# A change to a kernel

A Trainium2 kernel in raw Bass. Each change is traced through the code before it is run; then its result is given, and at the end why.

## The inputs

From the reference program:

~~~python
kernel_name = 'mk_gnn_ffn_d1_gnn_r8_4cca5f'
~~~

The reference program's inputs, by name, type and shape:

~~~text
x: float32 [6250, 256]
src: int32 [100000]
dst: int32 [100000]
edge_weight: float32 [100000]
L0_gnn_weight: float32 [32, 256]
L0_gnn_gamma: float32 [256]
L0_gnn_beta: float32 [256]
L0_ffn_W_gat: float32 [256, 16]
L0_ffn_att_src: float32 [4, 4]
L0_ffn_att_dst: float32 [4, 4]
L0_ffn_b_gat: float32 [16]
L0_ffn_ln_gamma: float32 [16]
L0_ffn_ln_beta: float32 [16]
L0_ffn_W1: float32 [4, 256, 512]
L0_ffn_b1: float32 [4, 512]
L0_ffn_W2: float32 [4, 512, 256]
L0_ffn_b2: float32 [4, 256]
L0_ffn_edge_index: int32 [2, 131072]
~~~

## The kernel

This version passes the check below. Parts that the changes do not touch are left out, as marked.

~~~python
import concourse.bass as bass
import concourse.mybir as mybir
from contextlib import ExitStack, contextmanager
P = 128
IDX = [[0, 1, 2, 3, 4, 5, 6, 7], [1, 0, 3, 2, 5, 4, 7, 6], [2, 3, 0, 1, 6, 7, 4, 5], [3, 2, 1, 0, 7, 6, 5, 4],
       [4, 5, 6, 7, 0, 1, 2, 3], [5, 4, 7, 6, 1, 0, 3, 2], [6, 7, 4, 5, 2, 3, 0, 1], [7, 6, 5, 4, 3, 2, 1, 0]]
SIGN = [[1, 1, 1, 1, 1, 1, 1, 1], [1, -1, 1, -1, 1, -1, -1, 1], [1, -1, -1, 1, 1, 1, -1, -1],
        [1, 1, -1, -1, 1, -1, 1, -1], [1, -1, -1, -1, -1, 1, 1, 1], [1, 1, -1, 1, -1, -1, -1, 1],
        [1, 1, 1, -1, -1, 1, -1, -1], [1, -1, 1, 1, -1, -1, 1, -1]]
BIG = 1e30
EPS = 1e-5
class Chain:
    def __init__(self, eng, sem):
        self.eng, self.sem, self.base, self.n, self.turn = eng, sem, 0, 0, None
    def value(self):
        return self.base + self.n if self.turn is None else self.turn + (self.base + self.n)
    def __call__(self, ins):
        self.mark(ins)
        self.wait()
    def mark(self, ins):
        ins.then_inc(self.sem, 1)
        self.n += 1
    def wait(self):
        self.eng.wait_ge(self.sem, self.value())
    @contextmanager
    def loop(self, first, end, per):
        self.base, self.n = self.base + self.n - first * per, 0
        with self.eng.Fori(first, end) as i:
            self.turn = i * per
            yield i
            assert self.n == per, (self.n, per)
        self.base, self.n, self.turn = self.base + end * per, 0, None
def gnn_moe(nc, x, src, dst, edge_weight, gnn_w, gnn_gamma, gnn_beta, w_gat, att_src, att_dst, b_gat,
            ln_gamma, ln_beta, w1, b1, w2, b2, edge_index, out):
    f32, bf16, i32, u32 = mybir.dt.float32, mybir.dt.bfloat16, mybir.dt.int32, mybir.dt.uint32
    ALU, ACT, AX = mybir.AluOpType, mybir.ActivationFunctionType, mybir.AxisListType
    N, D = x.shape
    NT = -(-N // P)
    NP = NT * P
    LAST = N - (NT - 1) * P
    E1 = src.shape[0]
    FULL = E1 // P
    REST = E1 - FULL * P
    ROWB = -(-(FULL + 1 + NT + 1) // P)
    STEPS = FULL + 1 + NT
    HS = 13
    TURNS = 32
    assert TURNS * 2 * HS >= STEPS and (TURNS + 1) * 2 * HS <= ROWB * P
    WW = 4
    assert (NT - 1) % WW == 0
    E2 = edge_index.shape[1]
    RUN = E2 // P
    GT = 4
    HT = 16
    RT = RUN // (2 * HT)
    assert RT == TURNS and RUN % (2 * HT) == 0
    CH = 2 * HT
    NE, FF = w1.shape[0], w1.shape[2]
    H = w_gat.shape[1] // NE
    HE = H * NE
    KD = D // P
    MF = FF // P
    TB = 2 * P
    FT = NP // TB
    assert FT * TB + P == NP and FT < TURNS and FT % 2 == 0
    LOADS = 7
    LN = NT // LOADS
    CT = 3
    LAG = 2
    N0 = CT + 2
    N1 = N0 + (NT - 1) // 2
    W = HE + 2 * H
    LF = H + HE
    SINK = E2
    def dram(name, shape, dt=f32):
        return nc.dram_tensor(name, shape, dt).ap()
# ... lines 77 to 87 left out
    with ctx:
        def sb(name, shape, dt=f32):
            return ctx.enter_context(nc.sbuf_tensor(name, shape, dt))
        def sem(name):
            return ctx.enter_context(nc.semaphore(name))
        regA = sb("regA", [P, NT * D])
        xa = regA[:, :].rearrange("p (n d) -> p n d", n=NT)
        gnn = regA[:, :].rearrange("p (k n) -> p k n", k=KD)
        regB = sb("regB", [P, NT * D])
        acc = regB[:, :].rearrange("p (k n) -> p k n", k=KD)
        x3T = acc
        regC = sb("regC", [P, 2 * HS * (D + P)])
        rows = regC[:, 0:2 * HS * D].rearrange("p (a s d) -> p a s d", a=2, s=HS)
        onehot = regC[:, 2 * HS * D:2 * HS * (D + P)].rearrange("p (a s d) -> p a s d", a=2, s=HS)
        w1s = regC[:, 0:NE * KD * FF].rearrange("p (e k f) -> p e k f", e=NE, k=KD)
        w2s = regC[:, NE * KD * FF:NE * KD * FF + NE * MF * D].rearrange("p (e k f) -> p e k f", e=NE, k=MF)
        iokb = regC[:, 0:ROWB * P].bitcast(i32)
        ham4 = regC[:, ROWB * P:ROWB * P + D]
        st1 = regC[:, 2 * ROWB * P:2 * ROWB * P + NT * 6].rearrange("p (n s) -> p n s", n=NT)
        EX = NE * (KD * FF + MF * D)
        EXB = EX + NE * D
        oltb = regC[:, EXB:EXB + GT * P].bitcast(bf16).rearrange("p (a b c) -> p a b c", a=2, b=GT)
        assert EXB + GT * P <= 2 * HS * (D + P)
        b2s = regC[0:1, EX:EX + NE * D].rearrange("p (e d) -> p e d", e=NE)
        RD = 3 * ROWB * P
        erow = regB[:, 0:RD].rearrange("p (c q e) -> p c q e", c=ROWB, q=3)
        eint = regB[:, RD:2 * RD].bitcast(i32).rearrange("p (c q e) -> p c q e", c=ROWB, q=3)
        strow = regB[:, 2 * RD:3 * RD].rearrange("p (c q e) -> p c q e", c=ROWB, q=3)
        before = regB[:, 3 * RD:3 * RD + ROWB * ROWB * P // 2].bitcast(bf16).rearrange("p (c k) -> p c k", c=ROWB)
        adraw = regA[:, 0:H * RUN].rearrange("p (t h) -> p t h", h=H)
        adst = regA[:, H * RUN:2 * H * RUN].rearrange("p (h t) -> p h t", h=H)
        at = 2 * H * RUN
        yo = regA[:, at:at + 2 * NE * D].rearrange("p (a e d) -> p a e d", a=2, e=NE)
        at += 2 * NE * D
        lc = regA[:, at:at + 2 * CH * W].rearrange("p (a t w) -> p a t w", a=2, t=CH)
        at += 2 * CH * W
        hc = regA[:, at:at + W * CH].rearrange("p (w t) -> p w t", w=W)
        assert at + W * CH <= NT * D
        regE = sb("regE", [P, 4 * ROWB * P + 16])
        stcol = regE[:, 0:RD].rearrange("p (q k) -> p q k", q=3)
        step_src = regE[:, RD:RD + ROWB * P].bitcast(u32)
        xin = regE[:, 0:2 * D].rearrange("p (a d) -> p a d", a=2)
        x2o = regE[:, 2 * D:4 * D].rearrange("p (a d) -> p a d", a=2)
        x3 = regE[:, 4 * D:6 * D].rearrange("p (a d) -> p a d", a=2)
        olt = regE[:, 6 * D:6 * D + 2 * GT * P].rearrange("p (a b c) -> p a b c", a=2, b=GT)
        at = 6 * D + 2 * GT * P
        run4 = regE[:, at:at + GT * GT * NT].rearrange("p (a b c) -> p a b c", a=GT, b=GT)
        at += GT * GT * NT
        ub = regE[:, at:at + GT * P // 2].bitcast(bf16).rearrange("p (a b) -> p a b", a=GT)
        assert at + GT * P // 2 <= 4 * ROWB * P + 16
        icol = regE[:, 0:RUN].bitcast(i32)
        hold = regE[:, RUN:2 * RUN]
# ... lines 140 to 143 left out
        lo = sb("lo", [P, RUN + HT], bf16)
        hi = sb("hi", [P, RUN + HT], bf16)
        ol = sb("ol", [P, 2, HT, P], bf16)
        ohf = sb("ohf", [P, 2 * HT * NT], bf16)
        oh = ohf[:, :].rearrange("p (a b c) -> p a b c", a=2, b=HT)
        olf = ol[:, :, :, :].rearrange("p a b c -> p (a b c)").bitcast(f32)
        hh = olf[:, 0:MF * TB].rearrange("p (m t) -> p m t", m=MF)
        at = MF * TB
# ... lines 152 to 158 left out
        iof = sb("iof", [P, P])
        iob = sb("iob", [P, P], bf16)
# ... lines 161 to 167 left out
        ZC = 148
        ZR = (E2 + NP) * H // P // ZC
# ... lines 170 to 179 left out
        CB = -(-NP // 512)
# ... lines 181 to 190 left out
        jki = sb("jki", [P, ROWB], i32)
        wins = sb("wins", [1, 2 * TURNS, 16], i32)
        idxr = sb("idxr", [P, 2, 16], u32)
        cnt = sb("cnt", [P, NT])
        basef = sb("basef", [P, NT])
        tots = sb("tots", [P, NT])
        totx = sb("totx", [P, NT + 1])
        gm = sb("gm", [P, GT, NT])
        posr = sb("posr", [P, 2, HT], u32)
        payr = sb("payr", [P, 2, HT, 2])
        tt = sb("tt", [P, KD, P])
        xt = sb("xt", [P, KD, P])
        stn = sb("stn", [P, 6])
        mvn = sb("mvn", [P, 2])
        sdn = sb("sdn", [P, 1])
        rsn = sb("rsn", [P, 1])
        nbn = sb("nbn", [P, 1])
        wg = sb("wg", [P, KD, W])
        attb = sb("attb", [P, 2, HE])
        wt = sb("wt", [P, HE])
        tab = sb("tab", [P, NT, W])
        vcol = sb("vcol", [P, 1])
        runp = sb("runp", [P, 4])
        runi = sb("runi", [P, 1], i32)
        posf = sb("posf", [P, GT])
# ... lines 216 to 226 left out
        arow = sb("arow", [P, W])
        grow = sb("grow", [P, 2, HT, W])
        gidx = sb("gidx", [P, 2, HT], u32)
        ham = grow[:, :, :, :].rearrange("p a b c -> p (a b c)")[:, 0:KD * D].rearrange("p (k d) -> p k d", k=KD)
        last = sb("last", [P, W])
        cin = sb("cin", [P, 4, LF])
        cout = sb("cout", [P, 2, LF])
        same = lo[:, 0:RUN]
        nfirst = sb("nfirst", [P, 1])
        fidx = sb("fidx", [P, 1], u32)
# ... lines 237 to 246 left out
        YB = NT * D // ((NE + 1) * D)
        YR = YB + 2 * HS * (D + P) // ((NE + 1) * D)
        PARTS = ((0, NT // 4 * 2), (NT // 4 * 2, NT))
        def gate(n):
            return f4[1][:, n * NE:(n + 1) * NE]
        diag = regE[:, 0:2 * NE * P].rearrange("p (a e c) -> p a e c", a=2, e=NE)
        def ring(b):
            reg, k = (regB, b) if b < YB else (regC, b - YB)
            return reg[:, k * (NE + 1) * D:(k + 1) * (NE + 1) * D].rearrange("p (e d) -> p e d", e=NE + 1)
        bank = [ctx.enter_context(nc.psum_tensor(f"bank{i}", [P, 512], f32)) for i in range(8)]
        def slot(s):
            return bank[s % 7][:, 0:D]
        SB = HS - 7
# ... lines 260 to 262 left out
        s_gat = sem("s_gat")
        s_par = sem("s_par")
        s_cst = sem("s_cst")
        s_cstv = sem("s_cstv")
        s_mv1, s_sd1, s_rs1, s_x1, s_x1d = sem("s_mv1"), sem("s_sd1"), sem("s_rs1"), sem("s_x1"), sem("s_x1d")
        s_rows, s_rowsd, s_bef, s_ik, s_iku, s_strow, s_dl, s_tr, s_win, s_wind = [
            sem(n) for n in ("s_rows", "s_rowsd", "s_bef", "s_ik", "s_iku", "s_strow", "s_dl", "s_tr", "s_win", "s_wind")]
        s_v = sem("s_v")
        s_idx, s_oh, s_hist, s_sel, s_step, s_acc = [sem(n) for n in ("s_idx", "s_oh", "s_hist", "s_sel", "s_step", "s_acc")]
        s_row = [sem("s_row0"), sem("s_row1")]
        s_zero, s_adz = sem("s_zero"), sem("s_adz")
# ... lines 274 to 283 left out
        s_wexp, s_noded, s_seidx, s_ads, s_srt, s_k0, s_arow, s_adr = [
            sem(n) for n in ("s_wexp", "s_noded", "s_seidx", "s_ads", "s_srt", "s_k0", "s_arow", "s_adr")]
        s_gidx = sem("s_gidx")
        s_grow = [sem("s_grow0"), sem("s_grow1")]
        s_sc, s_ww, s_lc = sem("s_sc"), sem("s_ww"), sem("s_lc")
        s_lcd = [sem("s_lcd0"), sem("s_lcd1")]
        s_up, s_hh, s_dn, s_yo = sem("s_up"), sem("s_hh"), sem("s_dn"), sem("s_yo")
        s_yd = [sem("s_yd0"), sem("s_yd1")]
        s_cin, s_ctr, s_ce, s_cx, s_cb, s_cbt, s_fidx, s_frow, s_fe, s_fx, s_fst, s_fixed = [
            sem(n) for n in ("s_cin", "s_ctr", "s_ce", "s_cx", "s_cb", "s_cbt", "s_fidx", "s_frow", "s_fe", "s_fx",
                             "s_fst", "s_fixed")]
        s_esum = [sem("s_esum0"), sem("s_esum1")]
        s_dis, s_uns, s_gnn = sem("s_dis"), sem("s_uns"), sem("s_gnn")
        s_uidx, s_urow, s_usel, s_uprod, s_uv = [sem(n) for n in ("s_uidx", "s_urow", "s_usel", "s_uprod", "s_uv")]
        s_tt, s_begun, s_begun_v = [sem(n) for n in ("s_tt", "s_begun", "s_begun_v")]
        s_ma, s_mx, s_sqv, s_sqa = sem("s_ma"), sem("s_mx"), sem("s_sqv"), sem("s_sqa")
        s_yl = [sem(f"s_yl{i}") for i in range(YR)]
        s_cmb, s_cmbp, s_gate, s_diag, s_sum = [sem(n) for n in ("s_cmb", "s_cmbp", "s_gate", "s_diag", "s_sum")]
        OB = 4
        s_out = [sem(f"s_out{i}") for i in range(OB)]
        def each(ap, n):
            return ap.unsqueeze(2).to_broadcast([ap.shape[0], ap.shape[1], n])
        def every(ap, n):
            return ap.unsqueeze(1).to_broadcast([ap.shape[0], n, ap.shape[1]])
        block = ctx.enter_context(nc.Block())
        @block.sync
        def _(sp):
            sp.sem_inc(s_hist, 2)
            sp.sem_inc(s_hh, MF)
            sp.sem_inc(s_yo, 2)
# ... lines 314 to 324 left out
            with nc.allow_non_contiguous_dma(reason="short parameter vectors"):
# ... lines 326 to 331 left out
                FN = (E1 - 1) // P
# ... lines 333 to 344 left out
                for g in range(4):
                    sp.dma_start(ham4[32 * g:32 * g + 32, :], gnn_w[:, :]).then_inc(s_par, 16)
                sp.dma_start(gam[:, :], gnn_gamma.rearrange("(m p) -> p m", p=P)).then_inc(s_par, 16)
                sp.dma_start(bet[:, :], gnn_beta.rearrange("(m p) -> p m", p=P)).then_inc(s_par, 16)
                sp.dma_start(wg[:, :, 0:HE], w_gat.rearrange("(k p) f -> p k f", p=P)).then_inc(s_par, 16)
                for q, a in ((0, att_src), (1, att_dst)):
                    sp.dma_start(attb[:, q, :], a.rearrange("h e -> (h e)").partition_broadcast(P)).then_inc(s_par, 16)
                for q, a in ((0, b_gat), (1, ln_gamma), (2, ln_beta)):
                    sp.dma_start(gatp[:, q, :], a.partition_broadcast(P)).then_inc(s_par, 16)
                for e in range(NE):
                    sp.dma_start(b1s[:, e, :], b1[e, :].rearrange("(m p) -> p m", p=P)).then_inc(s_par, 16)
            sp.wait_ge(s_rows, 1)
            sp.dma_start(rows_d.rearrange("(c p) w -> p c w", p=P), erow[:, :, :, :].rearrange("p c q e -> p c (q e)")).then_inc(s_rowsd, 16)
            for c in range(LOADS):
                sp.wait_ge(s_x1, c + 1)
# ... lines 360 to 364 left out
            sp.wait_ge(s_wind, 16)
            sp.dma_start(wins[:, :, 0:HS], win_d[0:2 * TURNS * HS].rearrange("(o a s) -> o a s", o=1, s=HS)).then_inc(s_wind, 16)
            sp.wait_ge(s_zero, 2)
            sp.dma_start(adst_d.rearrange("(p q t) h -> p q (t h)", p=P, q=ZR), every(zero[:, :], ZR)).then_inc(s_adz, 16)
            sp.dma_start(sorted_d.rearrange("(p q t) w -> p q (t w)", p=P, q=HT), every(zero[:, 0:P], HT)).then_inc(s_adz, 16)
            sp.dma_start(sums_d[SINK:SINK + 1, :], sinkrow[:, :]).then_inc(s_adz, 16)
            sp.wait_ge(s_gnn, 1)
            for e in range(NE):
                sp.dma_start(w1s[:, e, :, :], w1[e].rearrange("(k p) f -> p k f", p=P)).then_inc(s_wexp, 16)
                sp.dma_start(w2s[:, e, :, :], w2[e].rearrange("(k p) f -> p k f", p=P)).then_inc(s_wexp, 16)
            sp.dma_start(b2s, b2.rearrange("(a e) d -> a e d", a=1)).then_inc(s_wexp, 16)
            def load_x(n, hf, rows_n=P):
                sp.wait_ge(s_px, n + 1)
                sp.dma_start(xin[0:rows_n, hf, :], x[bass.ds(n * P, rows_n), :]).then_inc(s_xin[hf], 16)
            def store_x2(n, hf):
                sp.wait_ge(s_x2, n + 1)
                sp.dma_start(x2_d[bass.ds(n * P, P), :], x2o[:, hf, :]).then_inc(s_x2d[hf], 16)
            with sp.Fori(0, (NT - 1) // 2) as i:
                load_x(i * 2, 0)
# ... lines 384 to 398 left out
            def store_y(t):
                for a in range(2):
                    sp.wait_ge(s_yo, t * (2 * NE) + (2 * NE + 1 + a))
                    sp.dma_start(y_d[bass.ds(t * TB + a * P, P), :, :], yo[:, a, :, :]).then_inc(s_yd[a], 16)
            for t in range(LAG):
                store_y(t)
            sp.wait_ge(s_ads, 16 * NT)
            sp.dma_start(adraw, adst_d[0:E2, :].rearrange("(p t) h -> p t h", p=P)).then_inc(s_adr, 16)
            def store_sums(t, hf):
                sp.wait_ge(s_lc, t + 1)
                sp.dma_start(sums_d[0:E2, :].rearrange("(p t) w -> p t w", p=P)[:, bass.ds(t * CH, CH), :],
                             lc[:, hf, :, :]).then_inc(s_lcd[hf], 16)
            AHEAD = 4
# ... lines 412 to 427 left out
            def store_out(k):
                m = P if k < NT - 1 else LAST
                sp.wait_ge(s_cmbp if k % 2 else s_cmb, k // 2 + 1)
                sp.dma_start(out[k * P:k * P + m, :], ring(k % YR)[0:m, NE, :]).then_inc(s_out[k % OB], 16)
            LEAD = 4
# ... lines 433 to 447 left out
        def _(pool):
# ... lines 449 to 459 left out
            pool.wait_ge(s_iku, 1)
            pool.wait_ge(s_rowsd, 16)
            for c in range(ROWB):
                pool.indirect_dma_start(strow[:, c, :, :].rearrange("p q e -> p (q e)"), None, rows_d,
                                        bass.IndirectOffsetOnAxis(ap=iku[:, c:c + 1], axis=0)).then_inc(s_strow, 16)
            pool.wait_ge(s_x1d, 16 * LOADS)
            with pool.Fori(0, TURNS) as i:
                for hf in range(2):
                    pool.wait_ge(s_idx, i * 2 + (hf + 1))
                    pool.sem_inc(s_begun, 1)
                    for s in range(HS):
                        pool.indirect_dma_start(rows[:, hf, s, :], None, x1_d,
                                                bass.IndirectOffsetOnAxis(ap=idxr[:, hf, s:s + 1], axis=0)
                                                ).then_inc(s_row[hf], 16)
            pool.wait_ge(s_uns, 1)
            uns = pool.value_load(unsorted[0:1, 0:1], min_val=0, max_val=1)
            with pool.If(uns > 0):
                with pool.Fori(0, FULL + 1) as k:
                    pool.wait_ge(s_uidx, k + 1)
                    pool.sem_inc(s_begun, 1)
                    pool.indirect_dma_start(rows[:, 0, 0, :], None, x1_d,
                                            bass.IndirectOffsetOnAxis(ap=idxr[:, 0, 0:1], axis=0)).then_inc(s_urow, 16)
            pool.wait_ge(s_adz, 16 * 3)
            with pool.Fori(0, RT) as i:
                for hf in range(2):
                    for g in range(HT // GT):
                        pool.wait_ge(s_pos, i * (2 * HT // GT) + (hf * (HT // GT) + g + 1))
                        pool.sem_inc(s_begun, 1)
                        for t in range(g * GT, (g + 1) * GT):
                            pool.indirect_dma_start(sorted_d, bass.IndirectOffsetOnAxis(ap=posr[:, hf, t:t + 1], axis=0),
                                                    payr[:, hf, t, :], None, bounds_check=E2 - 1,
                                                    oob_is_err=False).then_inc(s_scat[hf], 16)
            pool.wait_ge(s_tab, NT)
            pool.wait_ge(s_seidx, 1)
# ... lines 494 to 503 left out
            with pool.Fori(0, RT) as i:
                for hf in range(2):
                    pool.wait_ge(s_gidx, i * 2 + (hf + 1))
                    pool.sem_inc(s_begun, 1)
                    with pool.If(run > i * CH + hf * HT):
                        for t in range(HT):
                            pool.indirect_dma_start(grow[:, hf, t, :], None, node_d,
                                                    bass.IndirectOffsetOnAxis(ap=gidx[:, hf, t:t + 1], axis=0)
                                                    ).then_inc(s_grow[hf], 16)
# ... lines 513 to 524 left out
        def _(act):
            act.wait_ge(s_cstv, 1)
            for c in range(LOADS + 1):
                if c < LOADS:
                    part = slice(c * LN, (c + 1) * LN)
                    act.wait_ge(s_mv1, c + 1)
                    act.activation(sd1[:, part], mv1[:, part, 1], ACT.Sqrt, bias=eps[:, :], scale=1.0).then_inc(s_sd1, 1)
                if c:
                    act.wait_ge(s_rs1, c)
                    for n in range((c - 1) * LN, c * LN):
                        ins = act.activation(xa[:, n, :], xa[:, n, :], ACT.Identity, bias=nb1[:, n:n + 1], scale=rs1[:, n:n + 1])
                    ins.then_inc(s_x1, 1)
            def olt_copy(g, par, tp):
                act.wait_ge(s_trp, g + 1)
                act.wait_ge(s_g, g + 2)
                one = bank[par][:, :].bitcast(bf16)[:, 0:GT * P]
                act.activation(oltb[:, par, :, :].rearrange("p a b -> p (a b)"), one, ACT.Copy)
                act.activation(olt[:, par, :, :].rearrange("p a b -> p (a b)"), one, ACT.Copy).then_inc(s_olt, 1)
            def rank(G, gi):
                act.wait_ge(s_r, G + 1)
                act.wait_ge(s_g, G + 1)
                act.activation(run4[:, gi, :, :].rearrange("p a b -> p (a b)"), bank[3][:, 0:GT * NT], ACT.Copy).then_inc(s_t, 1)
                olt_copy(G + 1, (gi + 1) % 2, None)
            def next_tanh(n):
                act.activation(tt[:, :, :], gnn[:, :, bass.ds(n * P, P)], ACT.Copy).then_inc(s_tt, 1)
            def node(n, hf, gi, turn, ahead=True):
                if gi == 0 and not (isinstance(n, int) and n == 0):
                    act.wait_ge(s_tabp, n)
                    act.activation(tab[:, bass.ds(n - 1, 1), :].rearrange("p a w -> p (a w)"), bank[7][:, 0:W], ACT.Copy).then_inc(s_tab, 1)
                if gi == 1:
                    act.wait_ge(s_mvn, n + 1)
                    act.activation(sdn[:, :], mvn[:, 1:2], ACT.Sqrt, bias=eps[:, :], scale=1.0).then_inc(s_sdn, 1)
                    act.wait_ge(s_x2d[hf], (turn + 1) * 16)
                    act.activation(x2o[:, hf, :], bank[5][:, 0:D], ACT.Copy).then_inc(s_x2, 1)
                    if ahead:
                        next_tanh(n + 1)
                if gi == 3:
                    act.wait_ge(s_x3t, n + 1)
                    act.activation(xt[:, :, :], bank[6][:, 0:D].rearrange("p (k n) -> p k n", k=KD), ACT.Copy)
                    act.activation(x3T[:, :, bass.ds(n * P, P)], bank[6][:, 0:D].rearrange("p (k n) -> p k n", k=KD),
                                   ACT.Copy).then_inc(s_x3c, 1)
            def gnn_block(b, w=512):
                act.wait_ge(s_bo, b + 1)
                for m in range(KD):
                    ins = act.activation(gnn[:, m, bass.ds(b * 512, w)], bank[5 + m][:, 0:w], ACT.Copy)
                ins.then_inc(s_bc, 1)
            def turn(i, extra):
                for hf in range(2):
                    for gi in range(NG):
# ... lines 574 to 578 left out
                        if extra == "bn" and hf == 1 and gi == 0:
                            act.wait_ge(s_sdb, 1)
                            act.activation(sdb[:, :], mvb[:, :, 1], ACT.Sqrt, bias=eps[:, :], scale=1.0).then_inc(s_sdb, 1)
                        if extra == "tanh":
                            k = hf * NG + gi
                            act.wait_ge(s_bnr, 1)
                            for m in range(KD):
                                part = gnn[:, m, k * (NP // 8):(k + 1) * (NP // 8)]
                                act.activation(part, part, ACT.Tanh, bias=bib[:, m:m + 1], scale=scb[:, m:m + 1]).then_inc(s_tanh, 1)
                        if extra == "nodes":
                            node(i * 2 + (hf - 2 * N0), hf, gi, i - N0)
# ... lines 590 to 593 left out
            NG = HT // GT
# ... lines 595 to 608 left out
            def gelu(i, e, m, T):
                act.wait_ge(s_up, i * (NE * MF) + (e * MF + m + 1))
                act.activation(hh[:, m, 0:T], bank[m][:, 0:T], ACT.Gelu, bias=b1s[:, e, m:m + 1], scale=1.0).then_inc(s_hh, 1)
            def outputs(i, e, halves=2):
                for a in range(halves):
                    act.wait_ge(s_dn, i * (2 * NE) + (halves * e + a + 1))
                    if e == 0:
                        act.wait_ge(s_yd[a], (i + 1) * 16)
                    act.activation(yo[:, a, e, :], bank[4 + a][:, 0:D], ACT.Copy).then_inc(s_yo, 1)
            def experts(i, halves=2):
                T = halves * P
# ... lines 620 to 631 left out
            def exponentials(i):
                act.wait_ge(s_sc, i + 1)
                act.activation(rr[:, :, :], sc2[:, :, :], ACT.Exp)
                act.activation(ww[:, :, :], sc[:, :, :], ACT.Exp).then_inc(s_ww, 1)
# ... lines 636 to 650 left out
            def diagonals(n):
                j = n // 2
                if j >= 2:
                    act.wait_ge(s_sum, j - 1)
                for e in range(NE):
                    ins = act.activation(diag[:, j % 2, e, :], ident[:, :], ACT.Copy, scale=gate(n)[:, e:e + 1])
                ins.then_inc(s_diag, 1)
            def sum_copy(n):
                act.wait_ge(s_sum, n // 2 + 1)
                act.activation(ring(n % YR)[:, NE, :], bank[2 + n // 2 % 2][:, 0:D], ACT.Copy).then_inc(s_cmbp, 1)
            for q, (n0, n1) in enumerate(PARTS):
                hs = slice(n0 * H, n1 * H)
# ... lines 663 to 665 left out
                act.wait_ge(s_sqv, q + 1)
                act.activation(t49[:, 0, n0:n1], t49[:, 0, n0:n1], ACT.Sqrt, bias=eps[:, :], scale=1.0).then_inc(s_sqa, 1)
                act.wait_ge(s_ma, 2 * q + 2)
                act.activation(f4[2][:, hs], f4[2][:, hs], ACT.Exp).then_inc(s_mx, 1)
# ... lines 670 to 677 left out
        def _(dve):
# ... lines 679 to 708 left out
            v(dve.tensor_tensor(strow[:, :, 0, :], eint[:, :, 1, :], eint[:, :, 2, :], ALU.is_gt))
            dve.tensor_reduce(disorder[:, :], strow[:, :, 0, :], AX.XY, ALU.max).then_inc(s_dis, 1)
            def stats(c):
                dve.wait_ge(s_x[c], 16 if c < LOADS - 1 else 32)
                for n in range(c * LN, (c + 1) * LN):
                    ins = dve.bn_stats(st1[:, n, :], xa[:, n, :])
                v(ins)
                for n in range(c * LN, (c + 1) * LN):
                    ins = dve.bn_aggr(mv1[:, n, :], st1[:, n, :])
                ins.then_inc(s_mv1, 1)
            def norms(c):
                part = slice(c * LN, (c + 1) * LN)
                dve.wait_ge(s_sd1, c + 1)
                v(dve.reciprocal(rs1[:, part], sd1[:, part]))
                dve.scalar_tensor_tensor(nb1[:, part], mv1[:, part, 0], -1.0, rs1[:, part], ALU.mult, ALU.mult).then_inc(s_rs1, 1)
            WALK = 3
# ... lines 725 to 729 left out
            v(dve.tensor_scalar(disorder[:, :], bank[0][:, ROWB:ROWB + 1], 1.0, None, ALU.min))
            dve.tensor_copy(unsorted[:, :], disorder[:, :]).then_inc(s_uns, 1)
            v(dve.tensor_tensor(ikf[:, :], pidf[:, :], bank[0][:, 0:ROWB], ALU.subtract))
            v(dve.scalar_tensor_tensor(ikf[:, :], ikf[:, :], disorder[:, :], bank[0][:, 0:ROWB], ALU.mult, ALU.add))
            dve.tensor_copy(iku[:, :], ikf[:, :]).then_inc(s_iku, 1)
            v(dve.tensor_tensor(jkf[:, :], pidf[:, :], ikf[:, :], ALU.subtract))
            v(dve.tensor_scalar(jkf[:, :], jkf[:, :], float(NT - 1), float(P), ALU.min, ALU.mult))
            dve.tensor_copy(jki[:, :], jkf[:, :]).then_inc(s_win, 1)
            for c in range(WALK, LOADS):
                stats(c)
                norms(c - 1)
            norms(LOADS - 1)
            dve.wait_ge(s_strow, 16 * ROWB)
            for c in range(ROWB):
                ins = dve.tensor_scalar(strow[:, c, 1, :], strow[:, c, 1, :], jkf[:, c:c + 1], None, ALU.subtract)
            ins.then_inc(s_dl, 1)
            for q in range(3):
                dve.wait_ge(s_tr, q + 1)
                v.mark(dve.tensor_copy(stcol[:, q, 0:4 * P], bank[1 + 2 * q][:, :]))
                v.mark(dve.tensor_copy(stcol[:, q, 4 * P:ROWB * P], bank[2 + 2 * q][:, 0:(ROWB - 4) * P]))
            v.wait()
            v(dve.tensor_copy(step_src, stcol[:, 0, :]))
            dve.wait_ge(s_gat, 32)
            v.mark(dve.tensor_scalar(pay[:, 0:RUN, 1], sint[:, :], float(N - 1), 0.0, ALU.min, ALU.max))
            v(dve.tensor_scalar(pay[:, 0:RUN, 0], kint[:, :], 0.0, 2.0**33, ALU.is_lt, ALU.mult))
            v(dve.tensor_tensor(pay[:, 0:RUN, 0], pay[:, 0:RUN, 0], kint[:, :], ALU.add))
            v(dve.tensor_scalar(pay[:, 0:RUN, 0], pay[:, 0:RUN, 0], float(N), None, ALU.min))
            v(dve.tensor_copy(kint[:, :], pay[:, 0:RUN, 0]))
            v(dve.tensor_single_scalar(sint[:, :], kint[:, :], P - 1, ALU.bitwise_and))
            v(dve.tensor_copy(lo[:, 0:RUN], sint[:, :]))
            v(dve.tensor_single_scalar(sint[:, :], kint[:, :], 7, ALU.arith_shift_right))
            v(dve.tensor_copy(hi[:, 0:RUN], sint[:, :]))
            dve.wait_ge(s_par, 16 * 16)
            dve.memset(grow[:, :, :, :].rearrange("p a b c -> p (a b c)")[:, KD * D:], 0.0)
            S8 = D // 8
            for q in range(8):
                r = slice(32 * (q % 4), 32 * (q % 4) + 32)
                for p in range(8):
                    j = IDX[p][q]
                    dve.tensor_scalar(ham[r, q // 4, p * S8:(p + 1) * S8], ham4[r, j * S8:(j + 1) * S8],
                                      float(SIGN[p][q]), None, ALU.mult)
            for k in range(KD):
                for q in range(2):
                    v(dve.tensor_tensor(wt[:, :], wg[:, k, 0:HE], attb[:, q, :], ALU.mult))
                    v(dve.tensor_reduce(wg[:, k, HE + q * H:HE + (q + 1) * H], wt[:, :].rearrange("p (h e) -> p h e", h=H),
                                        AX.X, ALU.add))
            v(dve.memset(regB[:, :], 0.0))
            def weighted(k, hf, s):
                return dve.tensor_scalar(onehot[:, hf, s, :], iof[:, :], stcol[:, 1, bass.ds(k, 1)],
                                         stcol[:, 2, bass.ds(k, 1)], ALU.is_equal, ALU.mult)
            for hf in range(2):
                dve.tensor_copy(idxr[:, hf, 0:HS], step_src[:, hf * HS:(hf + 1) * HS]).then_inc(s_idx, 1)
            for hf in range(2):
                for s in range(HS):
                    ins = weighted(hf * HS + s, hf, s)
                ins.then_inc(s_sel, 1)
            regs = [dve.alloc_register(f"win{s}") for s in range(HS)]
            dve.wait_ge(s_wind, 32)
            with dve.Fori(0, TURNS) as i:
                for hf in range(2):
                    dve.wait_ge(s_hist, i * 2 + (hf + 1))
                    at = i * CH + hf * HT
                    dve.tensor_tensor(ol[:, hf, :, :], every(iob[:, :], HT), each(lo[:, bass.ds(at, HT)], P), ALU.is_equal)
                    dve.tensor_tensor(oh[:, hf, :, :], every(iob[:, 0:NT], HT), each(hi[:, bass.ds(at, HT)], NT),
                                      ALU.is_equal).then_inc(s_oh, 1)
                    dve.load(regs, wins[0:1, bass.ds(i * 2 + hf, 1), 0:HS])
                    for s in range(HS):
                        k = i * (2 * HS) + (hf * HS + s)
                        w = dve.snap(regs[s], min_val=0, max_val=(NT - 1) * P)
                        dve.wait_ge(s_step, k + 1)
                        dve.wait_ge(s_acc, k + SB)
                        dve.tensor_tensor(acc[:, :, bass.ds(w, P)], acc[:, :, bass.ds(w, P)],
                                          slot(s).rearrange("p (k n) -> p k n", k=KD), ALU.add).then_inc(s_acc, 1)
                        ins = weighted(k + 2 * HS, hf, s)
                    ins.then_inc(s_sel, 1)
                    dve.tensor_copy(idxr[:, hf, 0:HS], step_src[:, bass.ds((i + 1) * (2 * HS) + hf * HS, HS)]).then_inc(s_idx, 1)
            dve.wait_ge(s_sel, 2 * TURNS + 2)
            dve.wait_ge(s_acc, 2 * HS * TURNS + SB)
            uns = dve.value_load(unsorted[0:1, 0:1], min_val=0, max_val=1)
            with dve.If(uns > 0):
                u = Chain(dve, s_uv)
                wide = onehot[:, 0, 0:WW, :]
                dve.wait_ge(s_idx, 2 * TURNS + 2)
                u(dve.tensor_scalar(dcol[:, 0, :], iof[:, 0:WW], float(-P), float(-P), ALU.mult, ALU.add))
                with u.loop(0, FULL + 1, 1 + (NT - 1) // WW * 5) as k:
                    dve.tensor_copy(idxr[:, 0, 0:1], step_src[:, bass.ds(k, 1)]).then_inc(s_uidx, 1)
                    u(dve.tensor_scalar(dcol[:, 1, :], dcol[:, 0, :], stcol[:, 1, bass.ds(k, 1)], None, ALU.add))
                    for g in range((NT - 1) // WW):
                        u(dve.tensor_tensor(wide, every(iof[:, :], WW), each(dcol[:, 1, :], P), ALU.is_equal))
                        u.mark(dve.tensor_scalar(dcol[:, 1, :], dcol[:, 1, :], float(-WW * P), None, ALU.add))
                        u(dve.tensor_scalar(wide, wide, stcol[:, 2, bass.ds(k, 1)], None, ALU.mult))
                        dve.sem_inc(s_usel, 1)
                        dve.wait_ge(s_uprod, k * ((NT - 1) // WW) + (g + 1))
# ... lines 823 to 826 left out
                    dve.sem_inc(s_begun_v, 1)
            dve.sem_inc(s_gnn, 1)
            dve.wait_ge(s_hist, 2 * TURNS + 2)
            v(dve.tensor_copy(cnt[:, :], bank[7][:, 0:NT]))
            dve.tensor_tensor(vcol[:, :], cnt[:, NT - 1:NT], above[:, LAST:LAST + 1], ALU.mult).then_inc(s_cnt, 1)
# ... lines 832 to 846 left out
            def partition_of(out, pos):
                return dve.tensor_scalar(out, pos, runp[:, 1:2], runp[:, 2:3], ALU.mult, ALU.add)
            def place(out, pos, part):
                return dve.scalar_tensor_tensor(out, part, runp[:, 3:4], pos, ALU.mult, ALU.add)
            def onehots(G, hf, gi):
                g0 = gi * GT
                dve.tensor_tensor(ol[:, hf, g0:g0 + GT, :], every(iob[:, :], GT), each(lo[:, bass.ds(G * GT, GT)], P), ALU.is_equal)
                dve.tensor_tensor(oh[:, hf, g0:g0 + GT, :], every(iob[:, 0:NT], GT), each(hi[:, bass.ds(G * GT, GT)], NT),
                                  ALU.is_equal).then_inc(s_ol, 1)
            for g in range(HT // GT - 1):
                onehots(g, 0, g)
            def gnn_stats(b, w=512):
                dve.wait_ge(s_bc, b + 2)
                for m in range(KD):
                    ins = dve.bn_stats(stb[:, m, bass.ds(b, 1), :].rearrange("p a s -> p (a s)"), gnn[:, m, bass.ds(b * 512, w)])
                ins.then_inc(s_bn, 1)
            NG = HT // GT
            def products(G, hf, gi):
                g0 = gi * GT
                dve.wait_ge(s_g, G + 3)
                dve.tensor_tensor(gm[:, :, :], bank[4][:, 0:GT * NT].rearrange("p (a b) -> p a b", a=GT),
                                  oh[:, hf, g0:g0 + GT, :], ALU.mult).then_inc(s_gm, 1)
            def sums(G, i, hf, gi, meanwhile=None):
                g0 = gi * GT
                dve.wait_ge(s_gm, G + 1)
                v.mark(dve.tensor_reduce(posf[:, :], gm[:, :, :], AX.X, ALU.add))
                if gi == 0 and not (isinstance(i, int) and i == 0):
                    dve.wait_ge(s_scat[hf], i * (16 * HT))
                dve.tensor_copy(payr[:, hf, g0:g0 + GT, :], pay[:, bass.ds(i * CH + (hf * HT + g0), GT), :])
                if meanwhile:
                    meanwhile()
                v.wait()
                v(partition_of(posq[:, :], posf[:, :]))
                place(posr[:, hf, g0:g0 + GT], posf[:, :], posq[:, :]).then_inc(s_pos, 1)
            def rank(i, hf, gi):
                G = i * (2 * NG) + (hf * NG + gi)
# ... lines 883 to 889 left out
                def ahead():
                    onehots(G + (NG - 1), hf if gi == 0 else 1 - hf, (gi - 1) % NG)
# ... lines 892 to 895 left out
            def node(n, hf, gi):
                if gi == 0:
                    dve.wait_ge(s_px, n + 3)
                    v(dve.bn_stats(stn[:, :], bank[5][:, 0:D]))
                    dve.sem_inc(s_begun_v, 1)
                    dve.bn_aggr(mvn[:, :], stn[:, :]).then_inc(s_mvn, 1)
                if gi == 1:
                    dve.wait_ge(s_sdn, n + 1)
                    v(dve.reciprocal(rsn[:, :], sdn[:, :]))
                    dve.wait_ge(s_x2, n + 1)
                    dve.tensor_scalar(x3[:, hf, :], bank[5][:, 0:D], mvn[:, 0:1], rsn[:, :], ALU.subtract, ALU.mult).then_inc(s_x3, 1)
# ... lines 907 to 927 left out
            RG = 2 * 2 * NG
# ... lines 929 to 986 left out
            def chunk(i, j):
                t = i * 2 + j
                for hf in range(2):
# ... lines 990 to 995 left out
                    v(dve.tensor_copy(hc[:, :, hf * HT:(hf + 1) * HT], grow[:, hf, :, :].rearrange("p t w -> p w t")))
                    dve.tensor_copy(gidx[:, hf, :], pay[:, bass.ds((t + 1) * CH + hf * HT, HT), 1]).then_inc(s_gidx, 1)
                tc = bass.ds(t * CH, CH)
                v(dve.tensor_tensor(sc[:, :, :], hc[:, HE:HE + H, :], adst[:, :, tc], ALU.add))
# ... lines 1000 to 1023 left out
            def chunk_or_none(i, j):
                t, before_n = i * 2 + j, v.n
                with dve.If(gathered > t * CH):
                    chunk(i, j)
                with dve.Else():
                    dve.sem_inc(s_v, v.n - before_n)
                    dve.sem_inc(s_gidx, 2)
                    dve.sem_inc(s_sc, 1)
                    dve.sem_inc(s_lc, 1)
# ... lines 1033 to 1071 left out
            def h3(ap):
                return ap.rearrange("p (n h) -> p n h", h=H)
            def he(ap):
                return ap.rearrange("p (n f) -> p n f", f=HE)
            def bc(ap):
                return each(ap, NE)
            def g3(ap):
                return ap.rearrange("p (g e) -> p g e", e=NE)
            def score(q, n0, n1):
                C = n1 - n0
# ... lines 1082 to 1157 left out
        def _(pe):
            pe.wait_ge(s_bef, 1)
            pe.wait_ge(s_cstv, 1)
            for k in range(ROWB):
                for c in range(ROWB):
                    pe.matmul(bank[0][:, k:k + 1], before[:, c, k * P:(k + 1) * P], onesb[:, :], start=c == 0, stop=c == ROWB - 1)
            pe.wait_ge(s_dis, 1)
            pe.wait_ge(s_cst, 1)
            pe.matmul(bank[0][:, ROWB:ROWB + 1], ones[:, :], disorder[:, :], start=True, stop=True).then_inc(s_ik, 1)
            pe.wait_ge(s_dl, 1)
            pe.wait_ge(s_cst, 2)
            for q in range(3):
                for c in range(ROWB):
                    ins = pe.transpose(bank[1 + 2 * q + c // 4][:, (c % 4) * P:(c % 4 + 1) * P], strow[:, c, q, :], ident[:, :])
                ins.then_inc(s_tr, 1)
            pe.wait_ge(s_zero, 1)
            pe.matmul(bank[7][:, 0:NT], zero[:, 0:P], zero[:, 0:NT], start=True, stop=False, skip_group_check=True)
            with pe.Fori(0, TURNS) as i:
                for hf in range(2):
                    pe.wait_ge(s_oh, i * 2 + (hf + 1))
                    for t in range(HT):
                        ins = pe.matmul(bank[7][:, 0:NT], ol[:, hf, t, :], oh[:, hf, t, :], start=False, stop=False, skip_group_check=True)
                    ins.then_inc(s_hist, 1)
                    pe.wait_ge(s_row[hf], (i + 1) * (16 * HS))
                    pe.wait_ge(s_sel, i * 2 + (hf + 1))
                    for s in range(HS):
                        pe.wait_ge(s_acc, i * (2 * HS) + (hf * HS + s + 1))
                        for m in range(KD):
                            ins = pe.matmul(slot(s)[:, m * P:(m + 1) * P], rows[:, hf, s, m * P:(m + 1) * P],
                                            onehot[:, hf, s, :], start=True, stop=True)
                        ins.then_inc(s_step, 1)
            uns = pe.value_load(unsorted[0:1, 0:1], min_val=0, max_val=1)
            with pe.If(uns > 0):
                with pe.Fori(0, FULL + 1) as k:
                    pe.wait_ge(s_urow, (k + 1) * 16)
                    for g in range((NT - 1) // WW):
                        pe.wait_ge(s_usel, k * ((NT - 1) // WW) + (g + 1))
                        for m in range(KD):
                            ins = pe.matmul(bank[m][:, :], rows[:, 0, 0, m * P:(m + 1) * P],
                                            onehot[:, 0, 0:WW, :].rearrange("p a b -> p (a b)"), start=True, stop=True)
                        ins.then_inc(s_uprod, 1)
            pe.wait_ge(s_cnt, 1)
            pe.wait_ge(s_acc, 2 * HS * TURNS + SB)
            pe.matmul(bank[6][:, 0:NT], above[:, :], cnt[:, :], start=True, stop=True)
            pe.matmul(bank[6][:, 64:64 + NT], ones[:, :], cnt[:, :], start=True, stop=True)
            pe.matmul(bank[6][:, 128:129], ones[:, :], vcol[:, :], start=True, stop=True).then_inc(s_pre, 1)
            def gnn_block(b, w=512):
                pe.wait_ge(s_bc, b + 1)
                for m in range(KD):
                    for k in range(KD):
                        ins = pe.matmul(bank[5 + m][:, 0:w], ham[:, k, m * P:(m + 1) * P], acc[:, k, bass.ds(b * 512, w)],
                                        start=k == 0, stop=k == KD - 1)
                ins.then_inc(s_bo, 1)
            NG = HT // GT
            def transposes(hf, gi, par):
                for t in range(GT):
                    ins = pe.transpose(bank[par][:, :].bitcast(bf16)[:, t * P:(t + 1) * P], ol[:, hf, gi * GT + t, :], identb[:, :])
                ins.then_inc(s_trp, 1)
            def rank(i, hf, gi):
                G = i * (2 * NG) + (hf * NG + gi)
# ... lines 1218 to 1233 left out
            def places(G, hf, gi):
                g0 = gi * GT
                prev = run4[:, (gi - 1) % GT, GT - 1, :]
                pe.wait_ge(s_u, G + 1)
                pe.wait_ge(s_gm, G)
                for t in range(GT):
                    tb = prev if t == 0 else run4[:, gi, t - 1, :]
                    pe.matmul(bank[4][:, t * NT:(t + 1) * NT], olt[:, gi % 2, t, :], tb, start=True, stop=False, skip_group_check=True)
                    ins = pe.matmul(bank[4][:, t * NT:(t + 1) * NT], ub[:, t, :], oh[:, hf, g0 + t, :], start=False, stop=True,
                                    skip_group_check=True)
                ins.then_inc(s_g, 1)
            def node_rows(n):
                pe.wait_ge(s_x3c, n + 1)
                for k in range(KD):
                    ins = pe.matmul(bank[7][:, 0:W], xt[:, k, :], wg[:, k, :], start=k == 0, stop=k == KD - 1)
                ins.then_inc(s_tabp, 1)
# ... lines 1250 to 1301 left out
            def up(i, e, m, T):
                pe.wait_ge(s_hh, i * (NE * MF) + (e * MF + m + 1))
                for k in range(KD):
                    ins = pe.matmul(bank[m][:, 0:T], w1s[:, e, k, m * P:(m + 1) * P], x3T[:, k, bass.ds(i * TB, T)],
                                    start=k == 0, stop=k == KD - 1)
                ins.then_inc(s_up, 1)
            def down(i, e, halves=2):
                pe.wait_ge(s_hh, i * (NE * MF) + ((e + 2) * MF))
                for a in range(halves):
                    pe.wait_ge(s_yo, i * (2 * NE) + (halves * e + a + 3 - halves))
                    for k in range(MF):
                        pe.matmul(bank[4 + a][:, 0:D], hh[:, k, a * P:(a + 1) * P], w2s[:, e, k, :], start=k == 0, stop=False)
                    ins = pe.matmul(bank[4 + a][:, 0:D], ones[0:1, 0:P], b2s[0:1, e, :], start=False, stop=True)
                    ins.then_inc(s_dn, 1)
            def experts(i, halves=2):
                T = halves * P
                for e in range(NE):
                    up(i, e, 0, T)
                    up(i, e, 1, T)
                    if e:
                        down(i, e - 1, halves)
                    elif not (isinstance(i, int) and i == 0):
                        down(i - 1, NE - 1)
                    up(i, e, 2, T)
                    up(i, e, 3, T)
# ... lines 1327 to 1348 left out
_INS = ["x", "src", "dst", "edge_weight", "L0_gnn_weight", "L0_gnn_gamma", "L0_gnn_beta", "L0_ffn_W_gat",
        "L0_ffn_att_src", "L0_ffn_att_dst", "L0_ffn_b_gat", "L0_ffn_ln_gamma", "L0_ffn_ln_beta", "L0_ffn_W1",
        "L0_ffn_b1", "L0_ffn_W2", "L0_ffn_b2", "L0_ffn_edge_index"]
def kernel(**inputs):
# ... lines 1353 to 1358 left out
    for name in _INS:
        a = _np.ascontiguousarray(inputs[name])
        arrays[f"in_{name}_dram"] = a
        args.append(nc.dram_tensor(f"in_{name}_dram", a.shape, _mybir.dt.from_np(a.dtype), kind="ExternalInput").ap())
    shape = inputs["x"].shape
    args.append(nc.dram_tensor("out_0_dram", shape, _mybir.dt.float32, kind="ExternalOutput").ap())
# ... lines 1365 to 1368 left out
~~~

## The check

Each version is built for the chip and then run in the instruction-level simulator with its race detector on. The run must end, and the outputs must be finite and agree with the reference within bounds. A version can fail by a data race, a semaphore race, a deadlock, NaN or inf, wrong values, a read of memory that it has not written, or a refusal by the build. The simulator fills memory that was never written with NaN and refuses most reads of bytes that still belong to an earlier tile.

## Change 1, to the kernel above

~~~diff
--- before.py
+++ after.py
@@ -293,7 +293,7 @@
             sem(n) for n in ("s_cin", "s_ctr", "s_ce", "s_cx", "s_cb", "s_cbt", "s_fidx", "s_frow", "s_fe", "s_fx",
                              "s_fst", "s_fixed")]
         s_esum = [sem("s_esum0"), sem("s_esum1")]
-        s_dis, s_uns, s_gnn = sem("s_dis"), sem("s_uns"), sem("s_gnn")
+        s_dis, s_uns, s_gnn, s_ham = [sem(n) for n in ("s_dis", "s_uns", "s_gnn", "s_ham")]
         s_uidx, s_urow, s_usel, s_uprod, s_uv = [sem(n) for n in ("s_uidx", "s_urow", "s_usel", "s_uprod", "s_uv")]
         s_tt, s_begun, s_begun_v = [sem(n) for n in ("s_tt", "s_begun", "s_begun_v")]
         s_ma, s_mx, s_sqv, s_sqa = sem("s_ma"), sem("s_mx"), sem("s_sqv"), sem("s_sqa")
@@ -534,6 +534,14 @@
                     for n in range((c - 1) * LN, c * LN):
                         ins = act.activation(xa[:, n, :], xa[:, n, :], ACT.Identity, bias=nb1[:, n:n + 1], scale=rs1[:, n:n + 1])
                     ins.then_inc(s_x1, 1)
+            act.wait_ge(s_par, 16 * 16)
+            S8 = D // 8
+            for q in range(8):
+                r = slice(32 * (q % 4), 32 * (q % 4) + 32)
+                for p in range(8):
+                    j = IDX[p][q]
+                    act.activation(ham[r, q // 4, p * S8:(p + 1) * S8], ham4[r, j * S8:(j + 1) * S8], ACT.Copy,
+                                   scale=float(SIGN[p][q])).then_inc(s_ham, 1)
             def olt_copy(g, par, tp):
                 act.wait_ge(s_trp, g + 1)
                 act.wait_ge(s_g, g + 2)
@@ -739,6 +747,10 @@
                 stats(c)
                 norms(c - 1)
             norms(LOADS - 1)
+            dve.wait_ge(s_rowsd, 16)
+            v.mark(dve.memset(regB[:, 0:2 * RD], 0.0))
+            v.mark(dve.memset(regB[:, 3 * RD:], 0.0))
+            v.mark(dve.memset(grow[:, :, :, :].rearrange("p a b c -> p (a b c)")[:, KD * D:], 0.0))
             dve.wait_ge(s_strow, 16 * ROWB)
             for c in range(ROWB):
                 ins = dve.tensor_scalar(strow[:, c, 1, :], strow[:, c, 1, :], jkf[:, c:c + 1], None, ALU.subtract)
@@ -749,6 +761,16 @@
                 v.mark(dve.tensor_copy(stcol[:, q, 4 * P:ROWB * P], bank[2 + 2 * q][:, 0:(ROWB - 4) * P]))
             v.wait()
             v(dve.tensor_copy(step_src, stcol[:, 0, :]))
+            def weighted(k, hf, s):
+                return dve.tensor_scalar(onehot[:, hf, s, :], iof[:, :], stcol[:, 1, bass.ds(k, 1)],
+                                         stcol[:, 2, bass.ds(k, 1)], ALU.is_equal, ALU.mult)
+            for hf in range(2):
+                dve.tensor_copy(idxr[:, hf, 0:HS], step_src[:, hf * HS:(hf + 1) * HS]).then_inc(s_idx, 1)
+            v.mark(dve.memset(regB[:, 2 * RD:3 * RD], 0.0))
+            for hf in range(2):
+                for s in range(HS):
+                    ins = weighted(hf * HS + s, hf, s)
+                ins.then_inc(s_sel, 1)
             dve.wait_ge(s_gat, 32)
             v.mark(dve.tensor_scalar(pay[:, 0:RUN, 1], sint[:, :], float(N - 1), 0.0, ALU.min, ALU.max))
             v(dve.tensor_scalar(pay[:, 0:RUN, 0], kint[:, :], 0.0, 2.0**33, ALU.is_lt, ALU.mult))
@@ -760,38 +782,15 @@
             v(dve.tensor_single_scalar(sint[:, :], kint[:, :], 7, ALU.arith_shift_right))
             v(dve.tensor_copy(hi[:, 0:RUN], sint[:, :]))
             dve.wait_ge(s_par, 16 * 16)
-            dve.memset(grow[:, :, :, :].rearrange("p a b c -> p (a b c)")[:, KD * D:], 0.0)
-            S8 = D // 8
-            for q in range(8):
-                r = slice(32 * (q % 4), 32 * (q % 4) + 32)
-                for p in range(8):
-                    j = IDX[p][q]
-                    dve.tensor_scalar(ham[r, q // 4, p * S8:(p + 1) * S8], ham4[r, j * S8:(j + 1) * S8],
-                                      float(SIGN[p][q]), None, ALU.mult)
             for k in range(KD):
                 for q in range(2):
                     v(dve.tensor_tensor(wt[:, :], wg[:, k, 0:HE], attb[:, q, :], ALU.mult))
                     v(dve.tensor_reduce(wg[:, k, HE + q * H:HE + (q + 1) * H], wt[:, :].rearrange("p (h e) -> p h e", h=H),
                                         AX.X, ALU.add))
-            v(dve.memset(regB[:, :], 0.0))
-            def weighted(k, hf, s):
-                return dve.tensor_scalar(onehot[:, hf, s, :], iof[:, :], stcol[:, 1, bass.ds(k, 1)],
-                                         stcol[:, 2, bass.ds(k, 1)], ALU.is_equal, ALU.mult)
-            for hf in range(2):
-                dve.tensor_copy(idxr[:, hf, 0:HS], step_src[:, hf * HS:(hf + 1) * HS]).then_inc(s_idx, 1)
-            for hf in range(2):
-                for s in range(HS):
-                    ins = weighted(hf * HS + s, hf, s)
-                ins.then_inc(s_sel, 1)
             regs = [dve.alloc_register(f"win{s}") for s in range(HS)]
             dve.wait_ge(s_wind, 32)
             with dve.Fori(0, TURNS) as i:
                 for hf in range(2):
-                    dve.wait_ge(s_hist, i * 2 + (hf + 1))
-                    at = i * CH + hf * HT
-                    dve.tensor_tensor(ol[:, hf, :, :], every(iob[:, :], HT), each(lo[:, bass.ds(at, HT)], P), ALU.is_equal)
-                    dve.tensor_tensor(oh[:, hf, :, :], every(iob[:, 0:NT], HT), each(hi[:, bass.ds(at, HT)], NT),
-                                      ALU.is_equal).then_inc(s_oh, 1)
                     dve.load(regs, wins[0:1, bass.ds(i * 2 + hf, 1), 0:HS])
                     for s in range(HS):
                         k = i * (2 * HS) + (hf * HS + s)
@@ -803,6 +802,11 @@
                         ins = weighted(k + 2 * HS, hf, s)
                     ins.then_inc(s_sel, 1)
                     dve.tensor_copy(idxr[:, hf, 0:HS], step_src[:, bass.ds((i + 1) * (2 * HS) + hf * HS, HS)]).then_inc(s_idx, 1)
+                    dve.wait_ge(s_hist, i * 2 + (hf + 1))
+                    at = i * CH + hf * HT
+                    dve.tensor_tensor(ol[:, hf, :, :], every(iob[:, :], HT), each(lo[:, bass.ds(at, HT)], P), ALU.is_equal)
+                    dve.tensor_tensor(oh[:, hf, :, :], every(iob[:, 0:NT], HT), each(hi[:, bass.ds(at, HT)], NT),
+                                      ALU.is_equal).then_inc(s_oh, 1)
             dve.wait_ge(s_sel, 2 * TURNS + 2)
             dve.wait_ge(s_acc, 2 * HS * TURNS + SB)
             uns = dve.value_load(unsorted[0:1, 0:1], min_val=0, max_val=1)
@@ -1174,10 +1178,6 @@
             pe.matmul(bank[7][:, 0:NT], zero[:, 0:P], zero[:, 0:NT], start=True, stop=False, skip_group_check=True)
             with pe.Fori(0, TURNS) as i:
                 for hf in range(2):
-                    pe.wait_ge(s_oh, i * 2 + (hf + 1))
-                    for t in range(HT):
-                        ins = pe.matmul(bank[7][:, 0:NT], ol[:, hf, t, :], oh[:, hf, t, :], start=False, stop=False, skip_group_check=True)
-                    ins.then_inc(s_hist, 1)
                     pe.wait_ge(s_row[hf], (i + 1) * (16 * HS))
                     pe.wait_ge(s_sel, i * 2 + (hf + 1))
                     for s in range(HS):
@@ -1186,6 +1186,10 @@
                             ins = pe.matmul(slot(s)[:, m * P:(m + 1) * P], rows[:, hf, s, m * P:(m + 1) * P],
                                             onehot[:, hf, s, :], start=True, stop=True)
                         ins.then_inc(s_step, 1)
+                    pe.wait_ge(s_oh, i * 2 + (hf + 1))
+                    for t in range(HT):
+                        ins = pe.matmul(bank[7][:, 0:NT], ol[:, hf, t, :], oh[:, hf, t, :], start=False, stop=False, skip_group_check=True)
+                    ins.then_inc(s_hist, 1)
             uns = pe.value_load(unsorted[0:1, 0:1], min_val=0, max_val=1)
             with pe.If(uns > 0):
                 with pe.Fori(0, FULL + 1) as k:
~~~

### Trace

1. Inventory of the hunks.
 - Semaphores: `s_ham` is created.
 - ACT: after the `s_x1` loop, `act.wait_ge(s_par, 16 * 16)` and 64 Copy activations from `ham4` (regC) to `ham` (start of grow), each incrementing `s_ham`.
 - DVE: after `norms(LOADS - 1)`, a wait on `s_rowsd`, memsets of regB[0:2RD], regB[3RD:] and the grow tail.
 - DVE: after `step_src`, `weighted`, two `idxr` copies (`s_idx`), a memset of regB[2RD:3RD], and 26 one-hots (`s_sel`).
 - DVE: the old `ham` build, the regB memset and the old `idxr`/one-hot priming are removed.
 - DVE loop: the `ol`/`oh` block moves behind the accumulations.
 - PE: the histogram matmuls move behind the step matmuls, in two hunks.

2. Count on `s_par`. Printed increments are 4 for `ham4`, 2 for `gam`/`bet`, 1 for `wg`, 2 for `attb`, 3 for `gatp` and NE for `b1s`. The unchanged DVE wait uses the same total of 16 transfers, and it is a full-total wait, so ACT reads complete `ham4` data as far as those DMAs go. Activation operands are SBUF fp32 with immediate scale, which are legal, and they start at partitions 0, 32, 64, 96.

3. Early regB clearing. `erow` is read by the DMA to `rows_d`; `dve.wait_ge(s_rowsd, 16)` precedes the memset. `eint` is read by DVE in `v(dve.tensor_tensor(strow[:, :, 0, :], eint...` and that chain has waited. `before` is read by PE for bank 0; DVE has already read bank 0 results (`disorder`, `ikf`), which come with `s_ik`, attached to the last of those matmuls. The wait itself is in left-out lines. `strow` at [2RD:3RD] is written by the indirect DMAs and is not in the two early memsets. Its own memset follows `dve.wait_ge(s_tr, q + 1)` for q = 2, so all transposes have read it. Together the three cover regB. The marks count in `v`, and later `v(...)` calls wait for them before `acc` is touched. This closes.

4. DVE/PE loop order. `s_acc` must start at SB = 6, since DVE waits `k + SB` before accumulation k. PE step k waits for k + 1: k = 0..5 pass at once, k = 7 (bank 0 again) needs 8, meaning accumulations 0 and 1 are done. At k = 13, slot 0 again is bank 0, last used at k = 7; the value 14 means 8 accumulations, 0 to 7. At k = 18 (bank 5, last used at 12), 19 means 13 accumulations. The reuse closes.
 In trip i = 0, hf = 0, DVE needs `s_step` 1..13. PE gives these after `s_row[0]` 208 and `s_sel` 1, both primed before the loop. DVE then meets `s_hist` 1 (preset 2) and gives `s_oh` 1; PE then does the histogram, `s_hist` 3. In i = 1, hf = 0, DVE needs `s_hist` 3, already reachable. Middle i = 16, hf = 1: needs 34, and PE has given 2 + 32 after block (15, 1). Last, i = 31, hf = 1: `s_hist` 64, and the final wait 66 is 2 + 64. There is no cycle. `lo`/`hi` are still made before the loop.

5. Reading transposed banks. PE's first steps write banks 0..6, while DVE reads banks 1..6 for `stcol`. PE waits for `s_sel` 1, which DVE raises after `v.wait()` on those copies. That closes the bank question.

6. Readers of `ham`. PE's `gnn_block` reads it, with `pe.wait_ge(s_bc, b + 1)`; the first count is evidently preset, as DVE waits for `b + 2`. No printed wait reads `s_ham`. PE may be ordered behind ACT through a later ACT increment such as `s_t` or `s_olt`, in rank lines partly left out. That point stays undecided and is not needed for what follows.

7. Who else uses the bytes of `ham4`? `ham4 = regC[:, ROWB * P:ROWB * P + D]`. The assertion `(TURNS + 1) * 2 * HS <= ROWB * P` gives 858 <= ROWB * 128, so ROWB is at least 7; the transposes into two banks per q bound it by 8. `ham4` therefore starts at column 896 or 1024. `rows` is `regC[:, 0:2 * HS * D]`; with D = 256 (KD * P, and `xt` going through bank[6][:, 0:D] fits) it is 26 rows of D, 6656 columns. Columns 896..1151 lie in `rows[:, 0, 3, :]` and `rows[:, 0, 4, :]`; with ROWB = 8 they are exactly `rows[:, 0, 4, :]`. So the gather of half 0 overwrites `ham4`.

8. What holds the gather back? Pool waits `s_x1d` at 16 * LOADS and `s_idx` at 1. `s_x1d` follows `s_x1`, whose seven ACT increments all come before `act.wait_ge(s_par, 16 * 16)` and the 64 copies. `s_idx` comes from DVE's `idxr` copy. In the old code DVE built `ham` and had waited on `s_par` before that copy, so the gather was behind every `ham4` read. Now the DVE copy comes after `s_strow`, `s_tr` and `s_dl` work only, with neither a wait on `s_par` printed before it nor any on ACT's copies.
 Could the pool's left-out lines 449 to 459 contain the order? `s_ham` did not exist before this diff and no hunk adds a wait on it, so they cannot name it. ACT's 64 copies have no other increment until `s_olt`/`s_t` work, which follows the gather loop.

9. Following the first trip: pool sees `s_idx` = 1 and `s_x1d` = 112, then issues 13 gathers, of which s = 3/4 write `ham4`'s columns. ACT, after `s_x1` = 7, still reads the columns 64 times. The stores of x1 take about a DMA latency, roughly 2 µs fixed by the Trainium skill (DMA page), while 64 activations at near 186 ns each, less overlap, take longer. Overlap is thus plausible in time; regardless, no semaphore path connects the two. The conflicting pair is ACT read of `ham4` against the Pool DMA's write of `rows[:, 0, 3..4, :]`.

10. Other aliases: `onehot` begins at column 6656, beyond `ham4`. The grow tail memset starts after KD * D, so it does not touch `ham`. `grow` gathers come much later.

11. Weighing. The loop reordering and the regB clearing hold. The removed DVE ordering between `ham4`'s readers and the first row gather has no replacement, because `s_ham` is counted and never waited on. It is unordered on every schedule; the detector should report it before wrong `ham` values reach the output comparison. The forecast is a data race in SBUF, with corrupted `ham` weights as the later consequence.

Verdict before the run: it fails with a data race (chance of passing: 4 in 100).

### Result

The version failed with a data race.

~~~text
RaceCondition: Single-core race (core 0)
WRITE(regC) without proper synchronization with prior op READ(regC) which is Activation instruction #93, but this WRITE is only synchronized with Activation instructions through #56. The current op is SDMA packets on SWDGE queue 0 (qPoolDynamic) engines 0,1,2,3,4,5,6,7,8,9,10,11,12,13,14,15 (#10 on engine 0).
Prior Instruction I-1402 : ACT Activation out=[dt.float32@grow_set+384:[[768, 32], [1, 32]]] in=[dt.float32@regC_set+896:[[9984, 32], [1, 32]], 0, -1, 0] func=ActivationFunctionType.Copy  update:S[s_ham]++1
Current Instruction I-604 :  PL DMACopy out=[dt.float32@regC_set+768:[[9984, 128], [1, 256]]] in=[dt.float32@x1_d_set:[[256, 6272], [1, 256]], dt.uint32@idxr_set+3:[[32, 128], [1, 1]], R[Pool_last_index_602]] queue=qPoolDynamic mode=Copy oob_is_err=True cce_op=AluOpType.bypass single_packet=False ant_dge_precooked=False  update:S[s_row0]+=16
~~~

## Trying a fix

Steps 7 to 9 found it. The write at `regC` 768 is gather s = 3; #93 is `s_ham` copy 37 (q = 4, p = 4), reading column 896. #56 ends 7 square roots and 49 normalisations. Pool must wait for all 64 copies before its first row gather.

~~~diff
--- before.py
+++ after.py
@@ -464,4 +464,5 @@
                                         bass.IndirectOffsetOnAxis(ap=iku[:, c:c + 1], axis=0)).then_inc(s_strow, 16)
             pool.wait_ge(s_x1d, 16 * LOADS)
+            pool.wait_ge(s_ham, 64)
             with pool.Fori(0, TURNS) as i:
                 for hf in range(2):
~~~

Eight q by eight p give exactly 64 increments, so the count covers every `ham4` read before any gather. ACT needs only `s_par` after `s_x1`, so no cycle appears. PE's reads of `ham` follow through the gathers and `s_row`, and the later `w1s` loads follow through `s_gnn`. The main risk is an alias in left-out lines, such as where `kint` and `sint` lie, now that gathers may start before their use. Chance of passing: 85 in 100.

The patched version passed the check.

The pass confirms that 64 counts of `s_ham` order the gathers behind ACT's copies; the patched version was not run on a chip. It cures the fault and keeps the `ham` build on ACT. "before its first row gather" asks more than needed: only s = 3 and s = 4 of half 0 reach `ham4`. Lost is the overlap of the other early gathers with the copies. A DVE wait before its `idxr` copy would also serve.

## Why change 1 failed

The rule is from the message and the Trainium skill's architecture page: engines run in parallel and synchronize only through semaphores.

In the passing kernel DVE read `ham4` itself and ran `v` chains before its `idxr` copy, so the gather came behind. A chip would be exposed to wrong `ham` weights whenever the gather lands first (not run).

The trace in hindsight. The forecast of a data race was right. Steps 7 and 8 decided it, and both hold. The message settles step 7's open choice at ROWB = 7.

Step 9's timing was an estimate only. Step 3 leaned on an unprinted `s_ik` wait, and step 6 on a preset of `s_bc` it called "evidently preset". Step 6's doubt, PE reading `ham` with no wait on `s_ham`, is answered in the patched version by printed lines: Pool waits for all 64 copies, its gathers raise `s_row`, and PE waits for `s_row` before it comes to `gnn_block`.

To carry over. When work moves from one engine to another, list the aliases of every buffer it reads, and check that each later writer of those bytes, and each later reader of what the work writes, is ordered after the new engine's access, by its own wait or through a chain of waits. An increment that no wait counts orders nothing.
